# Splitting the Gelu out of the FFN route step on the Scalar engine, with its own schedule entry and semaphore

A Trainium2 kernel in raw Bass, reviewed for correctness before it was run.

## The reference

~~~python
import numpy as np
import jax
import jax.numpy as jnp
def _softmax(x, axis=-1):
    return jax.nn.softmax(x, axis=axis)
def _gelu(x):
    return jax.nn.gelu(x, approximate=True)
def _silu(x):
    return jax.nn.silu(x)
def _sigmoid(x):
    return jax.nn.sigmoid(x)
def _layernorm(x, axis=-1, eps=1e-05):
    m = jnp.mean(x, axis=axis, keepdims=True)
    v = jnp.var(x, axis=axis, keepdims=True)
    return (x - m) / jnp.sqrt(v + eps)
def _scatter_add(tgt, idx, src, axis=0):
    return tgt.at[idx].add(src)
def _segment_sum(src, seg, n):
    return jax.ops.segment_sum(src, seg, n)
kernel_name = 'mk_decoder_preln_d1_seqx_r2_4d025f'
def setup_inputs(seed: int=0):
    np.random.seed(seed)
    _w = jnp.asarray
    def _rec_inputs():
        import jax
        import jax.numpy as jnp
        _rk = jax.random.key(seed)
        x = 0.0002417 + 0.9998 * jax.random.normal(jax.random.fold_in(_rk, 1), (32, 224, 512), jnp.float32)
        _lenS = 224 - jax.random.randint(jax.random.fold_in(_rk, 7), (32,), 0, max(1, 224 // 4) + 1, jnp.int32)
        _lenS2 = 750 - jax.random.randint(jax.random.fold_in(_rk, 8), (32,), 0, max(1, 750 // 4) + 1, jnp.int32)
        _ctx_1024P = jax.random.normal(jax.random.fold_in(_rk, 11), (32, 16, 512), jnp.float32)
        _ctx_1024c = jax.random.dirichlet(jax.random.fold_in(_rk, 511), 0.3 * jnp.ones((16,), jnp.float32), (32, 750))
        _ctx_1024t = jnp.einsum('bsk,bkd->bsd', _ctx_1024c, _ctx_1024P)
        _ctx_1024t = _ctx_1024t * jax.lax.rsqrt(jnp.mean(jnp.square(_ctx_1024t)) + 1e-12) * 0.953939
        ctx_1024 = 7.22013e-05 + 1.00017 * (_ctx_1024t + 0.3 * jax.random.normal(jax.random.fold_in(_rk, 611), (32, 750, 512), jnp.float32))
        return (x, ctx_1024)
    x, ctx_1024 = _rec_inputs()
    def _L0_attn_setup():
        import jax, jax.numpy as jnp
        import numpy as np
        NUM_HEADS = 16
        key = jax.random.key(seed)
        ks = jax.random.split(key, 6)
        B, S, D = (2, 1024, 512)
        x = jax.random.normal(ks[0], (B, S, D), dtype=jnp.float32)
        s = 1.0 / np.sqrt(D)
        Wq = jax.random.normal(ks[1], (D, D), dtype=jnp.float32) * s
        Wk = jax.random.normal(ks[2], (D, D), dtype=jnp.float32) * s
        Wv = jax.random.normal(ks[3], (D, D), dtype=jnp.float32) * s
        Wff = jax.random.normal(ks[4], (D, D), dtype=jnp.float32) * s
        bff = jax.random.normal(ks[5], (D,), dtype=jnp.float32) * 0.01
        return {'x': x, 'Wq': Wq, 'Wk': Wk, 'Wv': Wv, 'Wff': Wff, 'bff': bff}
    _L0_attn_all = _L0_attn_setup()
    _L0_attn_in = {k: v for k, v in _L0_attn_all.items() if k in ('Wq', 'Wk', 'Wv', 'Wff', 'bff')}
    del _L0_attn_all
    def _L0_xattn_setup():
        import jax, jax.numpy as jnp
        import numpy as np
        D_MODEL = 512
        B, S = (4, 1024)
        key = jax.random.key(seed)
        ks = jax.random.split(key, 10)
        s = 1.0 / np.sqrt(D_MODEL)
        return {'k': jax.random.normal(ks[0], (B, S, D_MODEL), jnp.float32), 'v': jax.random.normal(ks[1], (B, S, D_MODEL), jnp.float32), 'q': jax.random.normal(ks[2], (B, S, D_MODEL), jnp.float32), 'Wk': jax.random.normal(ks[3], (D_MODEL, D_MODEL), jnp.float32) * s, 'Wv': jax.random.normal(ks[4], (D_MODEL, D_MODEL), jnp.float32) * s, 'bv': jnp.zeros((D_MODEL,), jnp.float32), 'Wq': jax.random.normal(ks[5], (D_MODEL, D_MODEL), jnp.float32) * s, 'bq': jnp.zeros((D_MODEL,), jnp.float32), 'Wo': jax.random.normal(ks[6], (D_MODEL, D_MODEL), jnp.float32) * s, 'bo': jnp.zeros((D_MODEL,), jnp.float32)}
    _L0_xattn_all = _L0_xattn_setup()
    _L0_xattn_in = {k: v for k, v in _L0_xattn_all.items() if k in ('Wk', 'Wv', 'bv', 'Wq', 'bq', 'Wo', 'bo')}
    del _L0_xattn_all
    def _L0_ffn_setup():
        import math
        import jax, jax.numpy as jnp
        import numpy as np
        B, S, H, BOT, RD, N, K = (4, 1024, 512, 128, 48, 2048, 8)
        key = jax.random.key(seed)
        ks = jax.random.split(key, 12)
        hidden_states = jax.random.normal(ks[0], (B, S, H), jnp.float32)
        q_proj_w = jax.random.normal(ks[1], (BOT, H), jnp.float32) * (1.0 / math.sqrt(H))
        router_w = jax.random.normal(ks[2], (RD, BOT), jnp.float32) * (1.0 / math.sqrt(BOT))
        aux_keys = jax.random.normal(ks[3], (N, BOT), jnp.float32) * 0.01
        aux_values = jax.random.normal(ks[4], (N, H), jnp.float32) * 0.02
        reliability_mask = jax.random.uniform(ks[5], (N,), jnp.float32)
        unc_w1 = jax.random.normal(ks[6], (H // 4, H), jnp.float32) * (1.0 / math.sqrt(H))
        unc_b1 = jnp.zeros((H // 4,), jnp.float32)
        unc_w2 = jax.random.normal(ks[7], (1, H // 4), jnp.float32) * 0.02
        unc_b2 = jnp.zeros((1,), jnp.float32)
        gate_w1 = jnp.asarray(0.5, jnp.float32)
        gate_bias = jnp.asarray(-1.0, jnp.float32)
        return {'hidden_states': hidden_states, 'q_proj_w': q_proj_w, 'router_w': router_w, 'aux_keys': aux_keys, 'aux_values': aux_values, 'reliability_mask': reliability_mask, 'unc_w1': unc_w1, 'unc_b1': unc_b1, 'unc_w2': unc_w2, 'unc_b2': unc_b2, 'gate_w1': gate_w1, 'gate_bias': gate_bias}
    _L0_ffn_all = _L0_ffn_setup()
    _L0_ffn_in = {k: v for k, v in _L0_ffn_all.items() if k in ('q_proj_w', 'router_w', 'aux_keys', 'aux_values', 'reliability_mask', 'unc_w1', 'unc_b1', 'unc_w2', 'unc_b2', 'gate_w1', 'gate_bias')}
    del _L0_ffn_all
    return {'x': x, 'ctx_1024': ctx_1024, 'L0_attn_Wq': _L0_attn_in['Wq'], 'L0_attn_Wk': _L0_attn_in['Wk'], 'L0_attn_Wv': _L0_attn_in['Wv'], 'L0_attn_Wff': _L0_attn_in['Wff'], 'L0_attn_bff': _L0_attn_in['bff'], 'L0_xattn_Wk': _L0_xattn_in['Wk'], 'L0_xattn_Wv': _L0_xattn_in['Wv'], 'L0_xattn_bv': _L0_xattn_in['bv'], 'L0_xattn_Wq': _L0_xattn_in['Wq'], 'L0_xattn_bq': _L0_xattn_in['bq'], 'L0_xattn_Wo': _L0_xattn_in['Wo'], 'L0_xattn_bo': _L0_xattn_in['bo'], 'L0_ffn_q_proj_w': _L0_ffn_in['q_proj_w'], 'L0_ffn_router_w': _L0_ffn_in['router_w'], 'L0_ffn_aux_keys': _L0_ffn_in['aux_keys'], 'L0_ffn_aux_values': _L0_ffn_in['aux_values'], 'L0_ffn_reliability_mask': _L0_ffn_in['reliability_mask'], 'L0_ffn_unc_w1': _L0_ffn_in['unc_w1'], 'L0_ffn_unc_b1': _L0_ffn_in['unc_b1'], 'L0_ffn_unc_w2': _L0_ffn_in['unc_w2'], 'L0_ffn_unc_b2': _L0_ffn_in['unc_b2'], 'L0_ffn_gate_w1': _L0_ffn_in['gate_w1'], 'L0_ffn_gate_bias': _L0_ffn_in['gate_bias']}
def reference(x, ctx_1024, L0_attn_Wq, L0_attn_Wk, L0_attn_Wv, L0_attn_Wff, L0_attn_bff, L0_xattn_Wk, L0_xattn_Wv, L0_xattn_bv, L0_xattn_Wq, L0_xattn_bq, L0_xattn_Wo, L0_xattn_bo, L0_ffn_q_proj_w, L0_ffn_router_w, L0_ffn_aux_keys, L0_ffn_aux_values, L0_ffn_reliability_mask, L0_ffn_unc_w1, L0_ffn_unc_b1, L0_ffn_unc_w2, L0_ffn_unc_b2, L0_ffn_gate_w1, L0_ffn_gate_bias):
    import jax
    import jax.numpy as jnp
    def _L0_attn_ref(x, Wq, Wk, Wv, Wff, bff):
        import jax, jax.numpy as jnp
        import numpy as np
        NUM_HEADS = 16
        B, S, D = x.shape
        H = NUM_HEADS
        Dh = D // H
        q = x @ Wq.T * (1.0 / jnp.sqrt(jnp.asarray(D, x.dtype)))
        k = x @ Wk.T
        v = x @ Wv.T
        q = q.reshape(B, S, H, Dh)
        k = k.reshape(B, S, H, Dh)
        v = v.reshape(B, S, H, Dh)
        scores = jnp.einsum('bqhd,bkhd->bhqk', q, k)
        attn = jax.nn.softmax(scores, axis=-1)
        out = jnp.einsum('bhqk,bkhd->bqhd', attn, v).reshape(B, S, D)
        return out @ Wff.T + bff
    def _L0_xattn_ref(k, v, q, Wk, Wv, bv, Wq, bq, Wo, bo):
        import jax, jax.numpy as jnp
        import numpy as np
        D_MODEL = 512
        B, S = (4, 1024)
        kp = jnp.einsum('bsd,ed->bse', k, Wk)
        vp = jnp.einsum('bsd,ed->bse', v, Wv) + bv
        qp = jnp.einsum('bsd,ed->bse', q, Wq) + bq
        scale = 1.0 / jnp.sqrt(jnp.float32(kp.shape[-1]))
        scores = jnp.einsum('bqd,bkd->bqk', qp, kp) * scale
        probs = jax.nn.softmax(scores, axis=-1)
        ctx = jnp.einsum('bqk,bkd->bqd', probs, vp)
        return jnp.einsum('bqd,ed->bqe', ctx, Wo) + bo
    def _L0_ffn_ref(hidden_states, q_proj_w, router_w, aux_keys, aux_values, reliability_mask, unc_w1, unc_b1, unc_w2, unc_b2, gate_w1, gate_bias):
        import math
        import jax, jax.numpy as jnp
        import numpy as np
        B, S, H, BOT, RD, N, K = (4, 1024, 512, 128, 48, 2048, 8)
        query = jnp.einsum('bsh,dh->bsd', hidden_states, q_proj_w)
        rq = jnp.einsum('bsd,rd->bsr', query, router_w)
        rk = jnp.einsum('nd,rd->nr', aux_keys, router_w)
        scores = jnp.einsum('bsr,nr->bsn', rq, rk) / math.sqrt(RD)
        scores = scores + reliability_mask[None, None, :]
        top_scores, top_idx = jax.lax.top_k(scores, K)
        mean = hidden_states.mean(axis=-1, keepdims=True)
        variance = ((hidden_states - mean) ** 2).mean(axis=-1)
        log_var = jnp.log1p(variance)
        normalized_var = log_var / (log_var.mean() + 1e-06)
        h1 = jax.nn.gelu(jnp.einsum('bsh,fh->bsf', hidden_states, unc_w1) + unc_b1, approximate=False)
        learned = (jnp.einsum('bsf,of->bso', h1, unc_w2) + unc_b2)[..., 0]
        uncertainty = jnp.clip(normalized_var * 0.5 + jax.nn.sigmoid(learned) * 2.5, 0.0, 5.0)
        gate = jax.nn.sigmoid(gate_w1 * uncertainty + gate_bias)
        w = jax.nn.softmax(top_scores, axis=-1)
        v = aux_values[top_idx]
        agg = jnp.einsum('bsk,bskh->bsh', w, v)
        out = hidden_states + gate[..., None] * agg
        return out
    x = x + _L0_attn_ref(_layernorm(x, axis=-1), L0_attn_Wq, L0_attn_Wk, L0_attn_Wv, L0_attn_Wff, L0_attn_bff)
    x = x + _L0_xattn_ref(ctx_1024, ctx_1024, _layernorm(x, axis=-1), L0_xattn_Wk, L0_xattn_Wv, L0_xattn_bv, L0_xattn_Wq, L0_xattn_bq, L0_xattn_Wo, L0_xattn_bo)
    x = x + _L0_ffn_ref(_layernorm(x, axis=-1), L0_ffn_q_proj_w, L0_ffn_router_w, L0_ffn_aux_keys, L0_ffn_aux_values, L0_ffn_reliability_mask, L0_ffn_unc_w1, L0_ffn_unc_b1, L0_ffn_unc_w2, L0_ffn_unc_b2, L0_ffn_gate_w1, L0_ffn_gate_bias)
    return x
_drawn_inputs = setup_inputs
def setup_inputs(seed=0):
    import zlib
    import numpy as np
    out = dict(_drawn_inputs(seed))
    spreads = {'L0_xattn_bv': (0.0, 0.1),
     'L0_xattn_bq': (0.0, 0.45),
     'L0_xattn_bo': (0.0, 0.1),
     'L0_ffn_unc_b1': (0.0, 0.8)}
    factors = {'L0_attn_Wq': 3.088,
     'L0_attn_Wk': 3.016,
     'L0_attn_bff': 6.089,
     'L0_ffn_q_proj_w': 8.0,
     'L0_ffn_router_w': 8.0,
     'L0_ffn_aux_keys': 8.0,
     'L0_ffn_aux_values': 8.0,
     'L0_ffn_unc_w1': 8.0,
     'L0_ffn_unc_w2': 8.0}
    for name, (base, spread) in spreads.items():
        noise = np.random.default_rng([zlib.crc32(name.encode()), seed]).standard_normal(out[name].shape)
        drawn = base * np.exp(spread * noise) if base else spread * noise
        out[name] = jnp.asarray(drawn.astype(out[name].dtype))
    for name, factor in factors.items():
        out[name] = (out[name] * factor).astype(out[name].dtype)
    return out
~~~

## The kernel before

This version passed the check below.

Parts that the change does not touch are left out, as marked.

~~~python
from contextlib import ExitStack
import concourse.bass as bass
from concourse import mybir
F32 = mybir.dt.float32
F32R = mybir.dt.float32r
U32 = mybir.dt.uint32
ALL = slice(None)
ALU = mybir.AluOpType
ACT = mybir.ActivationFunctionType
AX_X = mybir.AxisListType.X
AX_XY = mybir.AxisListType.XY
P = 128
B, S, D = 32, 224, 512
C = D // P
T, R = 2, S // 2
H = 16
DH = D // H
HB = P // DH
NB = H // HB
SK = 750
KC = 6
KP = SK // KC
HK = SK // 2
N, K8, RD = 2048, 8, 48
BOT = 128
LO = 64
RS = LO + RD
RK = RS + 1
KG = 2
SLOTS = 2
PARTS = K8 // KG
CHUNKS = T * PARTS
BANK = 512
EPS = 1e-5
BANKS = {"A": 4, "X": 2, "F": 2}
ORDER = (
    ("A", "score", 0), ("N", "stat", 0), ("A", "share", 0), ("X", "enter", 0), ("X", "enter", 1), ("A", "qk", 2),
    ("G", "gather", 1), ("N", "root", 0), ("X", "stat", 0), ("X", "root", 0), ("X", "norm", 0), ("A", "value", 0),
    ("N", "spread", 0), ("X", "turn", 0), ("F", "stat", 0), ("G", "sum", 2), ("A", "prob", 0), ("F", "root", 0),
    ("F", "norm", 0), ("X", "query", 0), ("G", "sum", 3), ("A", "score", 1), ("G", "gather", 2), ("F", "turn", 0),
    ("A", "share", 1), ("X", "score", 0), ("A", "qk", 3), ("G", "sum", 4), ("X", "score", 1), ("N", "center", 0),
    ("F", "route", 0), ("X", "prob", 0), ("A", "mix", 0), ("A", "prob", 1), ("F", "learn", 0), ("F", "score", 0),
    ("G", "sum", 5), ("A", "mix", 1), ("X", "prob", 1), ("F", "score", 1), ("A", "score", 2), ("F", "top", 0),
    ("G", "gather", 3), ("A", "share", 2), ("X", "mix", 0), ("X", "mix", 1), ("G", "sum", 6), ("A", "prob", 2),
    ("F", "score", 2), ("A", "score", 3), ("G", "sum", 7), ("X", "out", 0), ("F", "score", 3), ("A", "share", 3),
    ("X", "out", 1), ("A", "mix", 2), ("A", "prob", 3), ("F", "top", 1), ("F", "gather", 0), ("Q", "qk", 0),
    ("R", "load", 0), ("F", "sum", 0), ("Q", "qk", 1), ("A", "mix", 3), ("R", "bias", 0), ("F", "sum", 1),
)
LAST = (
    ("G", "gather", 1, 29), ("Z", "load", 14, 31), ("X", "enter", 0, 31), ("X", "enter", 1, 31),
    ("Z", "load", 11, 31), ("X", "stat", 0, 31), ("X", "root", 0, 31), ("X", "norm", 0, 31), ("X", "turn", 0, 31),
    ("Z", "load", 16, 31), ("Z", "load", 10, 31), ("X", "query", 0, 31), ("F", "stat", 0, 30), ("F", "root", 0, 30),
    ("F", "norm", 0, 30), ("G", "sum", 2, 29), ("F", "turn", 0, 30), ("G", "sum", 3, 29), ("G", "gather", 2, 29),
    ("Z", "load", 17, 31), ("X", "score", 0, 31), ("Z", "load", 6, 31), ("F", "route", 0, 30), ("Z", "load", 2, 31),
    ("Z", "load", 3, 31), ("Z", "load", 0, 31), ("G", "sum", 4, 29), ("X", "score", 1, 31), ("F", "learn", 0, 30),
    ("Z", "load", 9, 31), ("G", "sum", 5, 29), ("G", "gather", 3, 29), ("F", "score", 0, 30), ("Z", "load", 4, 31),
    ("X", "prob", 0, 31), ("F", "score", 1, 30), ("X", "prob", 1, 31), ("G", "sum", 6, 29), ("Z", "load", 7, 31),
    ("F", "top", 0, 30), ("F", "score", 2, 30), ("X", "mix", 0, 31), ("G", "sum", 7, 29), ("F", "gather", 0, 30),
    ("Z", "load", 8, 31), ("Z", "load", 1, 31), ("X", "mix", 1, 31), ("Z", "load", 18, 31), ("F", "score", 3, 30),
    ("Z", "load", 12, 31), ("F", "top", 1, 30), ("Z", "load", 15, 31), ("G", "sum", 0, 30), ("X", "out", 0, 31),
    ("X", "out", 1, 31), ("G", "sum", 1, 30), ("G", "gather", 1, 30), ("F", "stat", 0, 31), ("F", "root", 0, 31),
    ("F", "norm", 0, 31), ("Z", "load", 5, 31), ("Z", "log", 0, 31), ("Z", "gate", 0, 31), ("Z", "load", 13, 31),
    ("G", "sum", 2, 30), ("Z", "scale", 0, 31), ("Z", "scale", 1, 31), ("G", "sum", 3, 30), ("G", "gather", 2, 30),
    ("Z", "scale", 2, 31), ("F", "turn", 0, 31), ("F", "route", 0, 31), ("G", "sum", 4, 30), ("Z", "load", 25, 31),
    ("Z", "scale", 3, 31), ("Z", "scale", 4, 31), ("Z", "scale", 5, 31), ("F", "learn", 0, 31), ("G", "sum", 5, 30),
    ("G", "gather", 3, 30), ("Z", "scale", 6, 31), ("Z", "gate", 1, 31), ("F", "score", 0, 31), ("F", "score", 1, 31),
    ("F", "top", 0, 31), ("Z", "load", 28, 31), ("Z", "scale", 7, 31), ("Z", "load", 19, 31), ("Z", "scale", 8, 31),
    ("Z", "load", 27, 31), ("G", "sum", 6, 30), ("Z", "load", 21, 31), ("Z", "load", 23, 31), ("F", "score", 2, 31),
    ("Z", "scale", 9, 31), ("Z", "load", 22, 31), ("Z", "scale", 10, 31), ("G", "sum", 7, 30), ("F", "gather", 0, 31),
    ("F", "score", 3, 31), ("F", "top", 1, 31), ("Z", "scale", 11, 31), ("Z", "load", 20, 31), ("Z", "scale", 12, 31),
    ("Z", "scale", 13, 31), ("Z", "scale", 14, 31), ("G", "sum", 0, 31), ("G", "sum", 1, 31), ("G", "gather", 1, 31),
    ("Z", "scale", 15, 31), ("G", "sum", 2, 31), ("Z", "scale", 16, 31), ("G", "sum", 3, 31), ("G", "gather", 2, 31),
    ("G", "sum", 4, 31), ("Z", "scale", 17, 31), ("Z", "scale", 18, 31), ("Z", "scale", 19, 31), ("G", "sum", 5, 31),
    ("G", "gather", 3, 31), ("Z", "scale", 20, 31), ("Z", "load", 24, 31), ("Z", "scale", 21, 31),
    ("Z", "scale", 22, 31), ("Z", "scale", 23, 31), ("Z", "scale", 24, 31), ("G", "sum", 6, 31),
    ("Z", "load", 26, 31), ("Z", "scale", 25, 31), ("Z", "scale", 26, 31), ("Z", "scale", 27, 31),
    ("Z", "scale", 28, 31), ("Z", "scale", 29, 31), ("G", "sum", 7, 31), ("Z", "scale", 30, 31),
    ("Z", "scale", 31, 31),
)
FILLS = {("A", "qk"): 1, ("A", "value"): 2 * T, ("A", "score"): HB, ("A", "prob"): 2 * T,
         ("A", "mix"): 1,
         ("X", "enter"): 1, ("X", "turn"): 2, ("X", "query"): 2, ("X", "score"): 2, ("X", "prob"): 2,
         ("X", "mix"): 1, ("X", "out"): 1,
         ("F", "turn"): 2, ("F", "route"): 1, ("F", "learn"): 1, ("F", "score"): 2}
EXTRA_PREC = ((("N", "stat", 0), ("F", "turn", 0)), (("N", "stat", 0), ("X", "prob", 0)), (("X", "enter", 1), ("N", "center", 0)),
              (("N", "center", 0), ("A", "mix", 0)))
FIRST = (("N", "stat", 0), ("N", "root", 0), ("N", "spread", 0), ("W", "mean", 0), ("N", "center", 0), ("W", "split", 0),
         ("W", "mean", 1), ("W", "mean", 2), ("W", "split", 1), ("W", "split", 2), ("W", "keys", 0),
         ("W", "keys", 1), ("Q", "qk", 0), ("Q", "qk", 1), ("W", "keys", 2))
SETUP = {0: (("W", "keys", 3),),
         1: (("W", "router", 0), ("W", "route", 0), ("W", "m2", 0),),
         5: (("W", "m2", 1), ("W", "wff", 0), ("W", "m2", 2),),
         8: (("W", "m2", 3), ("W", "cb", 0), ("W", "m1", 0),),
# ... lines 94 to 96 left out
FILL = {}
JOBS = {"A": 0, "X": 0, "F": 0}
# ... lines 99 to 103 left out
N_STEPS, A_STEPS, X_STEPS, F_STEPS, G_STEPS = 3, 8, 5, 5, 12
MOMENTS = 3
def build(nc, x, ctx, attn_wq_t, attn_wk_t, attn_wv_t, attn_wff_t, attn_bff, x_wk, x_wv, x_bv, x_wq, x_bq,
# ... lines 107 to 109 left out
    with stack:
        def sb(name, shape, dt=F32):
            return stack.enter_context(nc.sbuf_tensor(name, shape, dt))
        def sem(name):
            return stack.enter_context(nc.semaphore(name))
        agg_dram = nc.dram_tensor("agg_scratch", [B, S, D], F32).ap()
        moments_dram = nc.dram_tensor("moments_scratch", [B, R, T], F32).ap()
        cb_dram = nc.dram_tensor("cb_scratch", [1, D], F32).ap()
# ... lines 118 to 127 left out
        rk = sb("rk", [RK, N], F32R)
        routeT = sb("routeT", [P, C, RS])
        unc1T = sb("unc1T", [P, C, BOT])
        ident = sb("ident", [P, P])
# ... lines 132 to 167 left out
        pxT = pT[0:KP, :, :]
        xnfT = pT[:, 0:C, :]
        xmax = sb("xmax", [R, T])
        xsum = sb("xsum", [R, T, 2])
        xrec = sb("xrec", [R, T])
        x2 = sb("x2", [R, T, D])
        rq = (sb("rq_hi", [RK, S], F32R), sb("rq_lo", [RK, S], F32R))
        sc = sb("sc", [P, N])
        h1 = sc[0:BOT, 0:S]
        top = sb("top", [R, T, K8])
        ntop = sb("ntop", [R, T])
# ... lines 179 to 195 left out
        psA = stack.enter_context(nc.psum_tensor("psA", [P, BANKS["A"], BANK], F32))
        psX = stack.enter_context(nc.psum_tensor("psX", [P, BANKS["X"], BANK], F32))
        psF = stack.enter_context(nc.psum_tensor("psF", [P, BANKS["F"], BANK], F32))
# ... lines 199 to 206 left out
        split = sem("split")
        look_up_loaded = sem("look_up_loaded")
        setup_full, setup_drained = sem("setup_full"), sem("setup_drained")
        const_step, const_ready = sem("const_step"), sem("const_ready")
        small_step, setup_hi, keys_split = sem("small_step"), sem("setup_hi"), sem("keys_split")
        waited = sem("waited")
        x_loaded, xt_loaded, xr_loaded, ctx_loaded, cxT_loaded = (sem(f"{n}_loaded") for n in ("x", "xt", "xr", "ctx", "cxT"))
        moments_stored, moments_spread, cb_stored = sem("moments_stored"), sem("moments_spread"), sem("cb_stored")
        xt_scaled, xT_split, xr_biased = sem("xt_scaled"), sem("xT_split"), sem("xr_biased")
        x1_normed, x1_biased = sem("x1_normed"), sem("x1_biased")
        rooted = {s: sem(f"{s}_rooted") for s in "NXF"}
        var_step, var_taken = sem("var_step"), sem("var_taken")
        x2_normed, base_ready, base_stored = sem("x2_normed"), sem("base_ready"), sem("base_stored")
        a_maxed, a_exped, a_shared, x_maxed = sem("a_maxed"), sem("a_exped"), sem("a_shared"), sem("x_maxed")
        sc_searched, top_ready, top_exped = sem("sc_searched"), sem("top_ready"), sem("top_exped")
        gathered = [sem(f"gathered{k}") for k in range(SLOTS)]
        summed, agg_stored = sem("summed"), sem("agg_stored")
        xT_hi, qk_hi, rq_hi, uT_hi, oT_hi = (sem(f"{n}_hi") for n in ("xT", "qk", "rq", "uT", "oT"))
        m2_hi, wff_hi, wff_split = sem("m2_hi"), sem("wff_hi"), sem("wff_split")
        small_loaded, mask_loaded = sem("small_loaded"), sem("mask_loaded")
        steps = {s: sem(f"dve_step_{s}") for s in "NAXFG"}
        log_done, lsum_spread, mean_full = sem("log_done"), sem("lsum_spread"), sem("mean_full")
        tail_step, gate_ready = sem("tail_step"), sem("gate_ready")
        logit_done, clip_ready = sem("logit_done"), sem("clip_ready")
        def wait(eng, s, value):
            if not (isinstance(value, int) and value <= 0):
                eng.wait_ge(s, value)
        def apart(eng):
            eng.sem_inc(waited, 1)
        def bank(s, j):
            return ps[s][:, j % banks[s], :]
        def spare(n):
            return (psX, psF)[n // 2 % 2][:, n % 2, :]
        def nth(s, j, b):
            return jobs[s] // banks[s] * b + j // banks[s]
        def head_job(k, h):
            first = FILL["A", "score", k]
            return first + (h - first) % HB
        def wait_free(eng, s, j, b):
            wait(eng, drained[s][j % banks[s]], nth(s, j, b))
        def wait_full(eng, s, j, b):
            wait(eng, full[s][j % banks[s]], nth(s, j, b) + 1)
        def wait_drained(eng, s, j, b):
            wait(eng, drained[s][j % banks[s]], nth(s, j, b) + 1)
        def with_setup():
            n = 0
# ... lines 253 to 301 left out
        CENTERED = 3
        KEYED, ROUTED = CENTERED + 4, CENTERED + 5
        WEIGHED, BIASED = ROUTED + 4, ROUTED + 5
        FOLDED, FILLED = BIASED + 4, BIASED + 5
        SMALL, LOOK_UPS = 8, 4
# ... lines 307 to 317 left out
        LATE = len(late)
        DIRECT, WHOLE = B - 3, B - 2
        base = {WHOLE: base30, WHOLE + 1: x2}
        GATED = (slice(0, T * (B - 1)), slice(T * (B - 1), T * B))
# ... lines 322 to 328 left out
        def _(sp):
# ... lines 330 to 365 left out
            def next_ctx(b, part):
                if part == 0 or (isinstance(b, int) and b == B - 1):
                    return
                wait_full(sp, "X", FILL["X", "mix", 1], b)
                if not (isinstance(b, int) and b + 3 >= B):
                    load_x(b + 3)
# ... lines 372 to 377 left out
            def spread_moments(b, _):
                sp.wait_ge(moments_stored, 16 * (b + 1))
                wait(sp, xt_scaled, b)
                sp.dma_start(spread[:, :], row(moments_dram, b).rearrange("r t -> (r t)").partition_broadcast(P))\
                    .then_inc(moments_spread, 16)
# ... lines 383 to 410 left out
            def load_agg(_, n):
# ... lines 412 to 418 left out
                elif k < 13:
                    wait_full(sp, "A", FILL["A", "mix", NB - 1], B - 1)
                elif k < 17:
                    wait_drained(sp, "X", FILL["X", "enter", 1], B - 1)
# ... lines 423 to 426 left out
                elif k < 24:
                    wait_full(sp, "X", FILL["X", "mix", 1], B - 1)
                else:
                    wait_drained(sp, "X", FILL["X", "out", 1], B - 1)
# ... lines 431 to 442 left out
        def _(pool):
# ... lines 444 to 453 left out
            nc.gpsimd.memset(rq[1][:, :].bitcast(F32), 0.0)
            nc.gpsimd.memset(rq[0][:, :].bitcast(F32), 1.0).then_inc(const_ready, 1)
            def bias_x(b, _):
                pool.wait_ge(xr_loaded, 16 * (b + 1))
# ... lines 458 to 465 left out
            def add_base(b, _):
                pool.wait_ge(x2_normed, b + 1)
                dst = x2
                if isinstance(b, int) and b >= WHOLE:
                    dst = base[b]
                    wait_full(pool, "A", FILL["A", "mix", NB - 1], B - 1)
                nc.gpsimd.tensor_tensor(dst[:, :, :], x2[:, :, :], xnf[:, :, :], ALU.add).then_inc(base_ready, 1)
                nc.gpsimd.tensor_tensor(var_part[:, :], mv["F"][:, :, 1], rstd["F"][:, :], ALU.mult).then_inc(var_step, 1)
                pool.wait_ge(var_step, b + 1)
                nc.gpsimd.tensor_tensor(columns(var_all, b), var_part[:, :], rstd["F"][:, :], ALU.mult).then_inc(var_taken, 1)
            def norm_root(s):
                def step(b, _):
                    pool.wait_ge(steps[s], per_batch[s] * b + MOMENTS)
                    if s == "N":
                        wait(pool, moments_stored, 16 * b)
                    apart(pool)
                    nc.gpsimd.tensor_tensor(rstd[s][:, :], ve[s][:, :], power[:, :], ALU.pow).then_inc(rooted[s], 1)
                return step
            def gather(b, c):
                t, part = divmod(c, PARTS)
                pool.wait_ge(sc_searched, T * b + t + 1)
                wait(pool, summed, CHUNKS * b + c + 1 - SLOTS)
                apart(pool)
                for k in range(KG):
# ... lines 490 to 511 left out
        def _(act):
# ... lines 513 to 517 left out
            act.dma_start(rwT[:, 0:RD], router_w_t).then_inc(look_up_loaded, 16)
            act.dma_start(rwT[:, LO:RS], router_w_t).then_inc(look_up_loaded, 16)
            act.dma_start(qw, q_proj_w).then_inc(look_up_loaded, 16)
            act.dma_start(unc1T[:, :, :], unc_w1_t.rearrange("(c p) f -> p c f", p=P)).then_inc(look_up_loaded, 16)
# ... lines 522 to 532 left out
            def copy_out(s, j, b, dst, src):
                wait_full(act, s, j, b)
                nc.scalar.copy(dst, src).then_inc(drained[s][j % banks[s]], 1)
            def chunks(s, j):
                return bank(s, j)[:, 0:2 * S].rearrange("p (c s) -> p c s", c=2)
            def moments_taken(b):
                outside = isinstance(b, int) and b >= B
                act.wait_ge(steps["N"], N_STEPS * B if outside else N_STEPS * b + 1)
            def turn(s, name, dst):
                def step(b, _):
                    if s == "F":
# ... lines 544 to 548 left out
            def center_hi(b, _):
                act.wait_ge(xt_scaled, b + 1)
                wait_full(act, "A", max(FILL["A", "value", 0] + 2 * T - 1, FILL["A", "qk", NB - 1]), b - 1)
                nc.scalar.copy(xT[0][:, :, :], centered[:, :, :]).then_inc(xT_hi, 1)
            def qk(b, k):
                j = FILL["A", "qk", k]
                wait_full(act, "A", j, b)
                nc.scalar.copy(qkT[0][:, k % 2, :], bank("A", j)[:, 0:2 * S]).then_inc(qk_hi, 1)
            def value(b, _):
                for t in range(T):
# ... lines 559 to 562 left out
            def exp_scores(b, k):
                if k >= 1:
                    wait_full(act, "A", FILL["A", "prob", k - 1] + 2 * T - 1, b)
                for t in range(T):
                    for h in range(HB):
                        if t == 0 and h % 2 == 0:
                            act.wait_ge(a_maxed, 2 * NB * b + 2 * k + h // 2 + 1)
                        last = nc.scalar.activation(pa[:, t, h, :], psA[0:R, h, t * S:(t + 1) * S], ACT.Exp,
                                                    bias=nmax[:, k % 2, h, t:t + 1], accum_out=rsum[:, k, t, h:h + 1])
                        if t == T - 1:
                            last.then_inc(drained["A"][h], 1)
                    if t < T - 1:
                        last.then_inc(a_exped, 1)
            def probs_turned(b, k):
                for t in range(T):
                    for c in range(T):
                        j = FILL["A", "prob", k] + T * t + c
                        copy_out("A", j, b, paT[:, c, :, t * R:(t + 1) * R],
                                 bank("A", j)[0:R, 0:HB * R].rearrange("p (h q) -> p h q", h=HB))
            def mixed(b, k):
                j = FILL["A", "mix", k]
                wait_full(act, "A", j, b)
                nc.scalar.copy(oT[0][:, k, :], bank("A", j)[:, 0:S]).then_inc(oT_hi, 1)
            def query(b, _):
                for j in range(2):
# ... lines 588 to 591 left out
                    for k in range(2):
                        c = 2 * j + k
                        last = nc.scalar.activation(gT[:, c, :], bank("X", job)[:, k * S:(k + 1) * S],
                                                    ACT.Identity, bias=gb[:, c:c + 1])
                    last.then_inc(drained["X"][job % banks["X"]], 1)
            def x_exp(b, t):
                if t == 0:
                    wait(act, base_ready, b)
                act.wait_ge(x_maxed, T * b + t + 1)
                for j in range(2):
                    job = FILL["X", "score", t] + j
                    nc.scalar.activation(px[:, t, j * HK:(j + 1) * HK], bank("X", job)[0:R, 0:HK], ACT.Exp,
                                         bias=xmax[:, t:t + 1], accum_out=xsum[:, t, j:j + 1])\
                        .then_inc(drained["X"][job % banks["X"]], 1)
            def x_probs_turned(b, t):
                if t == 0:
                    moments_taken(b + 2)
                j = FILL["X", "prob", t]
                copy_out("X", j, b, pxT[:, 0:3, t * R:(t + 1) * R],
                         bank("X", j)[0:KP, 0:3 * R].rearrange("p (j q) -> p j q", j=3))
            def x_mixed(b, part):
                j = FILL["X", "mix", part]
                wait_full(act, "X", j, b)
                nc.scalar.copy(uT[0][:, 2 * part:2 * part + 2, :], chunks("X", j)).then_inc(uT_hi, 1)
            def route(b, _):
                j = FILL["F", "route", 0]
                wait(act, sc_searched, T * b)
                if isinstance(b, int) and b == 0:
                    act.wait_ge(const_ready, 3)
                wait_full(act, "F", j, b)
                nc.scalar.copy(rq[0][0:RD, :], bank("F", j)[0:RD, 0:S])
                nc.scalar.copy(rq[0][LO:RS, :], bank("F", j)[LO:RS, 0:S])
                nc.scalar.activation(h1, bank("F", j)[:, S:2 * S], ACT.Gelu, bias=b1c[:, 0:1]).then_inc(rq_hi, 1)
            def f_score(b, part):
                t, half = divmod(part, 2)
                if half == 0:
                    wait(act, sc_searched, T * b + t)
                for n in (2 * half, 2 * half + 1):
                    j = FILL["F", "score", part] + n % 2
                    copy_out("F", j, b, sc[0:R, n * BANK:(n + 1) * BANK], bank("F", j)[0:R, :])
            def f_top(b, t):
                act.wait_ge(top_ready, T * b + t + 1)
                wait(act, summed, CHUNKS * (b - 1) + PARTS * (t + 1))
                nc.scalar.activation(wt[:, t, :], top[:, t, :], ACT.Exp, bias=ntop[:, t:t + 1],
                                     accum_out=wsum[:, t:t + 1]).then_inc(top_exped, 1)
            def split_hi(_, n):
                act.wait_ge(setup_drained, n + 1)
                for c in range(C):
                    nc.scalar.activation((wqT, wkT, wvT)[n][0][:, c, :], staged[n][:, c, :], ACT.Copy,
                                         scale=float(D) ** -0.5 if n == 0 else 1.0).then_inc(setup_hi, 1)
                if n == 2:
                    act.wait_ge(small_loaded, 16 * SMALL)
            def wff_hi_half(*_):
                act.wait_ge(wff_loaded, 16)
                act.wait_ge(keys_split, 2)
                nc.scalar.copy(wffT[0][:, :, :], wff).then_inc(wff_hi, 1)
            def m2_hi_half(_, c):
                act.wait_ge(setup_full, ROUTED + c + 1)
                nc.scalar.copy(m2[0][:, c, :], spare(ROUTED + c)).then_inc(m2_hi, 1)
            def log_var(*_):
                act.wait_ge(var_taken, B)
                nc.scalar.activation(var_all[:, :], var_all[:, :], ACT.Ln, bias=1.0, accum_out=lsum[:, :])\
                    .then_inc(log_done, 1)
            def logits(_, part):
                cols = gate[:, GATED[part]]
                wait_drained(act, "F", FILL["F", "learn", 0], B - 2 + part)
                nc.scalar.activation(cols, cols, ACT.Sigmoid, bias=b2c[:, 0:1]).then_inc(logit_done, 1)
                act.wait_ge(clip_ready, 2 * part + 2)
                nc.scalar.activation(cols, cols, ACT.Sigmoid, scale=gwc[:, 0:1], bias=gbc[:, 0:1]).then_inc(gate_ready, 1)
            def scale(_, n):
                if n >= WHOLE:
                    return
                if n < DIRECT:
                    act.wait_ge(late_loaded[n % LATE], 16 * (n // LATE + 1))
                else:
                    act.wait_ge(summed, CHUNKS * (n + 1))
                act.wait_ge(gate_ready, 1)
                for t in range(T):
                    last = nc.scalar.activation(late_tile[n][:, t, :], late_tile[n][:, t, :], ACT.Copy,
                                                scale=gate[:, T * n + t:T * n + t + 1])
                last.then_inc(scaled, 1)
            pipeline(act, {("Z", "log"): log_var, ("Z", "gate"): logits, ("Z", "scale"): scale,
                           ("W", "split"): split_hi, ("W", "wff"): wff_hi_half, ("W", "m2"): m2_hi_half, ("N", "center"): center_hi, ("A", "mix"): mixed,
                           ("A", "qk"): qk, ("Q", "qk"): qk, ("A", "value"): value, ("A", "score"): exp_scores, ("A", "prob"): probs_turned,
                           ("X", "turn"): turn("X", "turn", xnxT), ("X", "query"): query,
                           ("X", "score"): x_exp, ("X", "prob"): x_probs_turned, ("X", "mix"): x_mixed,
                           ("F", "turn"): turn("F", "turn", xnfT), ("F", "route"): route, ("F", "score"): f_score,
                           ("F", "top"): f_top})
        @block.vector
        def _(dve):
            count = {}
            def mark(s, ins):
                ins.then_inc(steps[s], 1)
                count[s] += 1
            def settle(s, b):
                dve.wait_ge(steps[s], per_batch[s] * b + count[s])
            def statistics(s, b, src):
                count[s] = 0
                for t in range(T):
                    last = nc.vector.bn_stats(stats[s][:, t, :], src[:, t, :])
                mark(s, last)
                settle(s, b)
                apart(dve)
                if s == "F":
                    wait(dve, var_taken, b)
                    apart(dve)
                for t in range(T):
# ... lines 699 to 717 left out
            def x_norm(b, _):
                wait_full(dve, "X", FILL["X", "prob", 1] + 1, b - 1)
                norm("X", b, x1, xnx, x1_normed)
            def f_stat(b, _):
# ... lines 722 to 724 left out
            def f_norm(b, _):
                if isinstance(b, int) and b == B - 1:
                    wait_full(dve, "X", FILL["X", "prob", 1] + 1, b)
                else:
                    wait_full(dve, "X", FILL["X", "turn", 0] + 1, b + 1)
                wait(dve, base_ready, b)
                norm("F", b, x2, xnf, x2_normed)
            def lo(dst, src, hi):
# ... lines 733 to 794 left out
            def x_out(b, t):
                if t == 0:
# ... lines 797 to 804 left out
                    else:
                        wait(dve, base_stored, 16 * b)
                j = FILL["X", "out", t]
                wait_full(dve, "X", j, b)
                nc.vector.scalar_tensor_tensor(x2[:, t, :], bank("X", j)[0:R, :], xrec[:, t:t + 1], x1[:, t, :],
                                               ALU.mult, ALU.add).then_inc(drained["X"][j % banks["X"]], 1)
            def route(b, _):
                j = FILL["F", "route", 0]
                dve.wait_ge(rq_hi, b + 1)
                lo(rq[1][0:RD, :], bank("F", j)[0:RD, 0:S], rq[0][0:RD, :]).then_inc(drained["F"][j % banks["F"]], 1)
            def learn(b, _):
                j = FILL["F", "learn", 0]
                wait_full(dve, "F", j, b)
                nc.vector.tensor_copy(columns(gate, b), bank("F", j)[0:R, 0:T]).then_inc(drained["F"][j % banks["F"]], 1)
            def f_top(b, t):
# ... lines 820 to 824 left out
                nc.vector.tensor_scalar(ntop[:, t:t + 1], top[:, t, 0:1], -1.0, None, ALU.mult).then_inc(top_ready, 1)
                nc.vector.max_index(idx[:, t, :], top[:, t, :], sc[0:R, :]).then_inc(sc_searched, 1)
                assert t == 0 or count["F"] == F_STEPS
            def g_sum(b, c):
# ... lines 829 to 831 left out
                if part == 0:
# ... lines 833 to 837 left out
                    if isinstance(b, int) and b >= DIRECT:
                        wait_full(dve, "A", FILL["A", "mix", NB - 1], B - 1)
                    else:
                        wait(dve, agg_stored, 16 * (T * b + t))
                else:
                    dve.wait_ge(summed, CHUNKS * b + c)
# ... lines 844 to 877 left out
            def router_split(*_):
# ... lines 879 to 881 left out
                dve.wait_ge(keys_split, 1)
                lo(rk[LO:RK, :], rk32[LO:RK, :], rk[LO:RK, :]).then_inc(keys_split, 1)
            def router_columns(*_):
                src = made_next()[:, 0:C * RD].rearrange("p (c r) -> p c r", c=C)
                nc.vector.tensor_copy(routeT[:, :, 0:RD], src)
                nc.vector.tensor_copy(routeT[:, :, LO:RS], src).then_inc(setup_drained, 1)
            def made_m2(_, c):
                dve.wait_ge(m2_hi, c + 1)
# ... lines 890 to 943 left out
        def _(pe):
# ... lines 945 to 955 left out
            def both(parts, *at):
                return tuple(part[at] for part in parts)
            def turn(s, name, src, ready):
                def step(b, _):
                    ready(b)
# ... lines 961 to 1015 left out
            def mixed(b, k):
                j = FILL["A", "mix", k]
                wait_drained(pe, "A", FILL["A", "prob", k] + 2 * T - 1, b)
                wait_free(pe, "A", j, b)
                for c in range(T):
# ... lines 1021 to 1024 left out
            def enter(b, t):
                if t == 0:
                    if isinstance(b, int) and b == 0:
                        pe.wait_ge(wff_split, 1)
                        pe.wait_ge(setup_drained, FILLED)
                    wait_drained(pe, "A", FILL["A", "mix", NB - 1], b)
                j = FILL["X", "enter", t]
                wait_free(pe, "X", j, b)
                filled("X", j, product3(bank("X", j)[0:R, :], [(both(oT, ALL, c, slice(t * R, (t + 1) * R)), both(wffT, ALL, c, ALL))
                                                               for c in range(C)]))
            def query(b, _):
                wait_drained(pe, "X", FILL["X", "turn", 0] + 1, b)
                for j in range(2):
                    job = FILL["X", "query", 0] + j
# ... lines 1039 to 1054 left out
            def x_probs(b, t):
                for j in range(2):
                    wait_drained(pe, "X", FILL["X", "score", t] + j, b)
                for j in range(2):
                    job = FILL["X", "prob", t] + j
                    wait_free(pe, "X", job, b)
                    for k in range(3):
# ... lines 1062 to 1064 left out
            def x_mix(b, part):
                if part == 0:
                    pe.wait_ge(ctx_loaded, 16 * 2 * (b + 1))
                    for j in range(2):
                        wait_drained(pe, "X", FILL["X", "prob", 1] + j, b)
                job = FILL["X", "mix", part]
                wait_free(pe, "X", job, b)
                for k in range(2):
                    i = 2 * part + k
                    last = product(bank("X", job)[:, k * S:(k + 1) * S],
                                   [(cxv[:, n, i * P:(i + 1) * P], pxT[:, n, :]) for n in range(KC)])
                filled("X", job, last)
            def x_out(b, t):
                if t == 0:
                    wait_drained(pe, "X", FILL["X", "mix", 1], b)
                job = FILL["X", "out", t]
                wait_free(pe, "X", job, b)
                filled("X", job, product3(bank("X", job)[0:R, :], [(both(uT, ALL, c, slice(t * R, (t + 1) * R)), both(m2, ALL, c, ALL))
                                                                   for c in range(C)]))
            def route(b, _):
                wait_drained(pe, "F", FILL["F", "turn", 0] + 1, b)
                j = FILL["F", "route", 0]
                wait_free(pe, "F", j, b)
                product(bank("F", j)[0:RS, 0:S], [(routeT[:, c, :], xnfT[:, c, :]) for c in range(C)])
                filled("F", j, product(bank("F", j)[:, S:2 * S], [(unc1T[:, c, :], xnfT[:, c, :]) for c in range(C)]))
            def learn(b, _):
                wait_drained(pe, "F", FILL["F", "route", 0], b)
                j = FILL["F", "learn", 0]
                wait_free(pe, "F", j, b)
                for t in range(T):
                    last = product(bank("F", j)[0:R, t:t + 1], [(h1[:, t * R:(t + 1) * R], w2c[:, :])])
                filled("F", j, last)
            def f_scores(b, part):
                if isinstance(b, int) and b == 0 and part == 0:
                    pe.wait_ge(keys_split, 2)
                t, half = divmod(part, 2)
                tile = slice(t * R, (t + 1) * R)
                for n in (2 * half, 2 * half + 1):
                    j = FILL["F", "score", part] + n % 2
                    cols = slice(n * BANK, (n + 1) * BANK)
                    wait_free(pe, "F", j, b)
                    filled("F", j, product(bank("F", j)[0:R, :],
                                           [(rq[0][:, tile], rk[:, cols]), (rq[1][:, tile], rk[:, cols])]))
            fills = [0]
            def place():
                wait(pe, setup_drained, fills[0] - 3)
                fills[0] += 1
                return spare(fills[0] - 1)
# ... lines 1113 to 1117 left out
            def router_key(_, n):
                if n == 0:
                    pe.wait_ge(const_ready, 3)
                    pe.wait_ge(keys_loaded, 16)
                    pe.wait_ge(look_up_loaded, 16 * LOOK_UPS)
                product(place()[0:RS, :], [(rwT, keysT[:, n * BANK:(n + 1) * BANK])]).then_inc(setup_full, 1)
            def router_columns(*_):
                dst = place()
# ... lines 1126 to 1150 left out
            pe.wait_ge(const_ready, 1)
            pipeline(pe, {("Z", "log"): log_mean, ("W", "mean"): mean_weight, ("W", "keys"): router_key, ("W", "route"): router_columns,
                          ("W", "m2"): make_m2,
                          ("W", "cb"): make_cb, ("W", "m1"): make_m1, ("W", "gb"): make_gb,
                          ("X", "turn"): turn("X", "turn", xnx, normed(x1_normed)),
                          ("F", "turn"): turn("F", "turn", xnf, normed(x2_normed)),
                          ("A", "qk"): qk, ("Q", "qk"): qk, ("A", "value"): value, ("A", "score"): scores,
                          ("A", "prob"): probs, ("A", "mix"): mixed, ("X", "enter"): enter,
# ... lines 1159 to 1161 left out
_INS = ['x', 'ctx_1024', 'L0_attn_Wq', 'L0_attn_Wk', 'L0_attn_Wv', 'L0_attn_Wff', 'L0_attn_bff', 'L0_xattn_Wk',
# ... lines 1163 to 1165 left out
_TURNED = ('L0_attn_Wq', 'L0_attn_Wk', 'L0_attn_Wv', 'L0_attn_Wff', 'L0_xattn_Wo', 'L0_ffn_router_w', 'L0_ffn_aux_keys',
           'L0_ffn_unc_w1')
def kernel(**inputs):
# ... lines 1169 to 1173 left out
    for name in _INS:
# ... lines 1175 to 1178 left out
        args.append(nc.dram_tensor(f"in_{name}", a.shape, mybir.dt.from_np(a.dtype), kind="ExternalInput").ap())
    a = np.asarray(inputs["ctx_1024"]).reshape(B, KP, KC, C, P).transpose(0, 4, 3, 2, 1)
    arrays["in_ctx_t"] = a = np.ascontiguousarray(a).reshape(B, P, C * SK)
    args.append(nc.dram_tensor("in_ctx_t", a.shape, mybir.dt.from_np(a.dtype), kind="ExternalInput").ap())
    a = np.asarray(inputs["x"]).reshape(B, S, C, P).transpose(0, 3, 2, 1)
    arrays["in_x_t"] = a = np.ascontiguousarray(a).reshape(B, P, C * S)
    args.append(nc.dram_tensor("in_x_t", a.shape, mybir.dt.from_np(a.dtype), kind="ExternalInput").ap())
    out = nc.dram_tensor("out", [B, S, D], F32, kind="ExternalOutput").ap()
# ... lines 1187 to 1189 left out
~~~

## The change

The Scalar engine's `route` step used to copy the router query out of PSUM, run the Gelu of the uncertainty branch, and only then release the Vector engine through `rq_hi`. The change signals `rq_hi` right after the two query copies. The Vector engine can then form the low half of the query without waiting for the Gelu. The Gelu becomes a schedule entry `("F", "gelu")` directly after each route, in `ORDER` and twice in `LAST`. It starts once the Vector engine has left the bank, and it announces `h1` to the Tensor engine through a new semaphore `h1_ready`.

~~~diff
--- before.py
+++ after.py
@@ -38,9 +38,9 @@
     ("G", "gather", 1), ("N", "root", 0), ("X", "stat", 0), ("X", "root", 0), ("X", "norm", 0), ("A", "value", 0),
     ("N", "spread", 0), ("X", "turn", 0), ("F", "stat", 0), ("G", "sum", 2), ("A", "prob", 0), ("F", "root", 0),
     ("F", "norm", 0), ("X", "query", 0), ("G", "sum", 3), ("A", "score", 1), ("G", "gather", 2), ("F", "turn", 0),
     ("A", "share", 1), ("X", "score", 0), ("A", "qk", 3), ("G", "sum", 4), ("X", "score", 1), ("N", "center", 0),
-    ("F", "route", 0), ("X", "prob", 0), ("A", "mix", 0), ("A", "prob", 1), ("F", "learn", 0), ("F", "score", 0),
+    ("F", "route", 0), ("F", "gelu", 0), ("X", "prob", 0), ("A", "mix", 0), ("A", "prob", 1), ("F", "learn", 0), ("F", "score", 0),
     ("G", "sum", 5), ("A", "mix", 1), ("X", "prob", 1), ("F", "score", 1), ("A", "score", 2), ("F", "top", 0),
     ("G", "gather", 3), ("A", "share", 2), ("X", "mix", 0), ("X", "mix", 1), ("G", "sum", 6), ("A", "prob", 2),
     ("F", "score", 2), ("A", "score", 3), ("G", "sum", 7), ("X", "out", 0), ("F", "score", 3), ("A", "share", 3),
     ("X", "out", 1), ("A", "mix", 2), ("A", "prob", 3), ("F", "top", 1), ("F", "gather", 0), ("Q", "qk", 0),
@@ -50,9 +50,9 @@
     ("G", "gather", 1, 29), ("Z", "load", 14, 31), ("X", "enter", 0, 31), ("X", "enter", 1, 31),
     ("Z", "load", 11, 31), ("X", "stat", 0, 31), ("X", "root", 0, 31), ("X", "norm", 0, 31), ("X", "turn", 0, 31),
     ("Z", "load", 16, 31), ("Z", "load", 10, 31), ("X", "query", 0, 31), ("F", "stat", 0, 30), ("F", "root", 0, 30),
     ("F", "norm", 0, 30), ("G", "sum", 2, 29), ("F", "turn", 0, 30), ("G", "sum", 3, 29), ("G", "gather", 2, 29),
-    ("Z", "load", 17, 31), ("X", "score", 0, 31), ("Z", "load", 6, 31), ("F", "route", 0, 30), ("Z", "load", 2, 31),
+    ("Z", "load", 17, 31), ("X", "score", 0, 31), ("Z", "load", 6, 31), ("F", "route", 0, 30), ("F", "gelu", 0, 30), ("Z", "load", 2, 31),
     ("Z", "load", 3, 31), ("Z", "load", 0, 31), ("G", "sum", 4, 29), ("X", "score", 1, 31), ("F", "learn", 0, 30),
     ("Z", "load", 9, 31), ("G", "sum", 5, 29), ("G", "gather", 3, 29), ("F", "score", 0, 30), ("Z", "load", 4, 31),
     ("X", "prob", 0, 31), ("F", "score", 1, 30), ("X", "prob", 1, 31), ("G", "sum", 6, 29), ("Z", "load", 7, 31),
     ("F", "top", 0, 30), ("F", "score", 2, 30), ("X", "mix", 0, 31), ("G", "sum", 7, 29), ("F", "gather", 0, 30),
@@ -60,9 +60,9 @@
     ("Z", "load", 12, 31), ("F", "top", 1, 30), ("Z", "load", 15, 31), ("G", "sum", 0, 30), ("X", "out", 0, 31),
     ("X", "out", 1, 31), ("G", "sum", 1, 30), ("G", "gather", 1, 30), ("F", "stat", 0, 31), ("F", "root", 0, 31),
     ("F", "norm", 0, 31), ("Z", "load", 5, 31), ("Z", "log", 0, 31), ("Z", "gate", 0, 31), ("Z", "load", 13, 31),
     ("G", "sum", 2, 30), ("Z", "scale", 0, 31), ("Z", "scale", 1, 31), ("G", "sum", 3, 30), ("G", "gather", 2, 30),
-    ("Z", "scale", 2, 31), ("F", "turn", 0, 31), ("F", "route", 0, 31), ("G", "sum", 4, 30), ("Z", "load", 25, 31),
+    ("Z", "scale", 2, 31), ("F", "turn", 0, 31), ("F", "route", 0, 31), ("F", "gelu", 0, 31), ("G", "sum", 4, 30), ("Z", "load", 25, 31),
     ("Z", "scale", 3, 31), ("Z", "scale", 4, 31), ("Z", "scale", 5, 31), ("F", "learn", 0, 31), ("G", "sum", 5, 30),
     ("G", "gather", 3, 30), ("Z", "scale", 6, 31), ("Z", "gate", 1, 31), ("F", "score", 0, 31), ("F", "score", 1, 31),
     ("F", "top", 0, 31), ("Z", "load", 28, 31), ("Z", "scale", 7, 31), ("Z", "load", 19, 31), ("Z", "scale", 8, 31),
     ("Z", "load", 27, 31), ("G", "sum", 6, 30), ("Z", "load", 21, 31), ("Z", "load", 23, 31), ("F", "score", 2, 31),
@@ -221,8 +221,9 @@
         sc_searched, top_ready, top_exped = sem("sc_searched"), sem("top_ready"), sem("top_exped")
         gathered = [sem(f"gathered{k}") for k in range(SLOTS)]
         summed, agg_stored = sem("summed"), sem("agg_stored")
         xT_hi, qk_hi, rq_hi, uT_hi, oT_hi = (sem(f"{n}_hi") for n in ("xT", "qk", "rq", "uT", "oT"))
+        h1_ready = sem("h1_ready")
         m2_hi, wff_hi, wff_split = sem("m2_hi"), sem("wff_hi"), sem("wff_split")
         small_loaded, mask_loaded = sem("small_loaded"), sem("mask_loaded")
         steps = {s: sem(f"dve_step_{s}") for s in "NAXFG"}
         log_done, lsum_spread, mean_full = sem("log_done"), sem("lsum_spread"), sem("mean_full")
@@ -614,15 +615,18 @@
                 wait_full(act, "X", j, b)
                 nc.scalar.copy(uT[0][:, 2 * part:2 * part + 2, :], chunks("X", j)).then_inc(uT_hi, 1)
             def route(b, _):
                 j = FILL["F", "route", 0]
-                wait(act, sc_searched, T * b)
                 if isinstance(b, int) and b == 0:
                     act.wait_ge(const_ready, 3)
                 wait_full(act, "F", j, b)
                 nc.scalar.copy(rq[0][0:RD, :], bank("F", j)[0:RD, 0:S])
-                nc.scalar.copy(rq[0][LO:RS, :], bank("F", j)[LO:RS, 0:S])
-                nc.scalar.activation(h1, bank("F", j)[:, S:2 * S], ACT.Gelu, bias=b1c[:, 0:1]).then_inc(rq_hi, 1)
+                nc.scalar.copy(rq[0][LO:RS, :], bank("F", j)[LO:RS, 0:S]).then_inc(rq_hi, 1)
+            def gelu(b, _):
+                j = FILL["F", "route", 0]
+                wait(act, sc_searched, T * b)
+                wait_drained(act, "F", j, b)
+                nc.scalar.activation(h1, bank("F", j)[:, S:2 * S], ACT.Gelu, bias=b1c[:, 0:1]).then_inc(h1_ready, 1)
             def f_score(b, part):
                 t, half = divmod(part, 2)
                 if half == 0:
                     wait(act, sc_searched, T * b + t)
@@ -674,9 +678,9 @@
                            ("W", "split"): split_hi, ("W", "wff"): wff_hi_half, ("W", "m2"): m2_hi_half, ("N", "center"): center_hi, ("A", "mix"): mixed,
                            ("A", "qk"): qk, ("Q", "qk"): qk, ("A", "value"): value, ("A", "score"): exp_scores, ("A", "prob"): probs_turned,
                            ("X", "turn"): turn("X", "turn", xnxT), ("X", "query"): query,
                            ("X", "score"): x_exp, ("X", "prob"): x_probs_turned, ("X", "mix"): x_mixed,
-                           ("F", "turn"): turn("F", "turn", xnfT), ("F", "route"): route, ("F", "score"): f_score,
+                           ("F", "turn"): turn("F", "turn", xnfT), ("F", "gelu"): gelu, ("F", "route"): route, ("F", "score"): f_score,
                            ("F", "top"): f_top})
         @block.vector
         def _(dve):
             count = {}
@@ -1088,8 +1092,9 @@
                 product(bank("F", j)[0:RS, 0:S], [(routeT[:, c, :], xnfT[:, c, :]) for c in range(C)])
                 filled("F", j, product(bank("F", j)[:, S:2 * S], [(unc1T[:, c, :], xnfT[:, c, :]) for c in range(C)]))
             def learn(b, _):
                 wait_drained(pe, "F", FILL["F", "route", 0], b)
+                pe.wait_ge(h1_ready, b + 1)
                 j = FILL["F", "learn", 0]
                 wait_free(pe, "F", j, b)
                 for t in range(T):
                     last = product(bank("F", j)[0:R, t:t + 1], [(h1[:, t * R:(t + 1) * R], w2c[:, :])])
~~~

## The check

The check is the build for the chip, then a run in the instruction-level simulator with its race detector on. The run must end, and the outputs must be finite and agree with the reference within bounds. The ways it can end:

A. it passes
B. a data race: two accesses to the same memory (SBUF, PSUM or DRAM) that nothing orders, a PSUM bank conflict among them
C. a semaphore race: a wait that different increments can meet, or an increment or clear that is not ordered with a wait and can change what the wait sees
D. deadlock or hang: instructions wait on each other for ever, whether the build finds the cycle, the simulator stops, or the run times out
E. NaN or inf turns up in an output or on the way
F. wrong values: finite, but they differ from the reference by more than the check allows
G. a read of memory that was never written or still holds another tile's data, or an access out of bounds
H. the build refuses the kernel: no space, an operand or instruction that the hardware rules do not allow, or a check of the builder such as low-precision accumulation
I. the chip stops the program with an error

## The review, before the run

**PSUM bank of the route job (highest risk).** The F jobs of a batch are turn 0–1, route 2, learn 3 and score 4–11. That is 12 jobs on two banks, six per bank per batch.
- Route sits on bank 0, and its drain brings `drained["F"][0]` to 6b+2.
- That drain is the Vector engine's `lo(rq[1][0:RD, :], ...)`, which now fires before the Gelu has read columns S:2S. The drain therefore no longer means that the bank is free.
- The next write to bank 0 is score job 4, whose `wait_free` asks only for 6b+2 and does not cover the Gelu.
- What covers it is Tensor engine program order. `learn` comes before score 0 and now has `pe.wait_ge(h1_ready, b + 1)`. Learn itself writes job 3, bank 1.
- The order route, gelu, learn, score 0 holds in `ORDER` and in `LAST` for batches 30 and 31. Closed.

**Bank collision between Scalar and Vector.** The Vector engine reads the bank after `rq_hi`, which follows both copies. The Gelu reads it after `wait_drained(act, "F", j, b)`, which follows the Vector read. The two never overlap.

**`rq[0]` and `rq[1]` written again.** `route` lost `wait(act, sc_searched, T * b)`, which also kept the previous batch's score matmuls away from `rq`.
- `wait_full(act, "F", j, b)` remains. The route product follows every score matmul of b-1 in the in-order Tensor stream.
- The Scalar engine has also already waited for all eight score jobs of b-1 in `f_score`.
- The Vector write of `rq[1]` inherits this through `rq_hi`. Closed.

**`h1`, which aliases `sc`.** The Vector search of batch b-1 reads `sc`, and the Gelu still waits `sc_searched` ≥ 2b before writing. The learn matmul reads after `h1_ready`. `f_score` overwrites the area only after score job 4 is full, and the Tensor engine issues that job after learn. Closed.

**`xnfT`, which aliases `pxT`.** The Scalar engine writes `pxT` in `x_probs_turned`, after `route` has waited for the full job. Both products that read `xnfT` are complete by then. Unchanged.

**Semaphore counts.** `rq_hi` and `h1_ready` each get one increment per batch against b+1. On `drained["F"][0]`, turn brings 6b+1 (Scalar) and route brings 6b+2 (Vector). The next increment is score 4 (Scalar), after learn and so after the Gelu. Only the Vector increment can meet the new wait at 6b+2. For b=0 the `sc_searched` wait is skipped, as before.

**Increment coverage.** `rq_hi` on the second copy also stands for the first copy on the same engine. The old code relied on the same thing.

**Deadlock.** The Scalar engine now stalls for the Vector engine's `route`, which is one schedule position earlier and waits only on `rq_hi`, already issued.
- The visible Vector work ahead of it depends on earlier positions or earlier batches.
- Learn waits for a Gelu placed before it. The shared order stays topological, in the tail too.

**Schedule tables.** `("F", "gelu")` has no entry in `FILLS`, like `("F", "stat")`, so job numbers stay the same. It uses no Vector steps, so `F_STEPS` holds. Only the Scalar dispatch table needs the name, since entries such as `("Z", "load")` are already absent from other engines' tables. If the `SETUP` keys counted raw `ORDER` indices, some weight work might move one place. Every engine would see the same move, and F does not run in that first pass.

**Legality and numerics.** Two waits before an activation already occur in `x_exp`, and three before a matmul in `x_probs`. Operands, dtypes and arithmetic are identical.

**Least trust.** The early drain of bank 0, whose safety rests on learn standing between route and score 0 on the Tensor engine.

A 90%, B 4%, C 1%, D 3%, E 0.3%, F 0.7%, G 0.3%, H 0.5%, I 0.2%
Forecast: A.

## The result

The version passed the check.

## An earlier try

An earlier version of this change failed with a data race:

~~~text
PsumBankConflict: PSUM bank conflict (core 0): DVE READ(psF) and the earlier Activation READ(psF) both use PSUM bank 6, partitions 0-31, and nothing orders them: the earlier instruction is Activation instruction #215 and engine DVE is only synchronized with Activation instructions through #214. Two engines may not access one 2048-byte PSUM bank within the same 32-partition quadrant at the same time, reads included and whether or not their bytes overlap (here partitions 0-127 on Activation and 0-47 on DVE): the bank is one single-ported RAM per partition and the hardware does not arbitrate. On trn2 the NEFF runs to completion and NRT reports TRAINIUM_NC_ERROR_TYPE_PSUM_COLLISION (NRT_EXEC_COMPLETED_WITH_ERR, code 1004), a colliding read can return corrupted data and a colliding Activation or DVE write is mostly dropped; measured for every pairing of a PE write, an Activation read or write and a DVE read or write in one block, clean across quadrants and across banks. Order the two with a semaphore wait, or put them on different banks. (neuron-cc's scheduler fences such pairs, in a pass concourse does not run; Tile serializes the accesses to each PSUM bank.)
[cut]
~~~

From that version to this one:

~~~diff
--- before.py
+++ after.py
@@ -618,19 +618,19 @@
                 j = FILL["F", "route", 0]
                 if isinstance(b, int) and b == 0:
                     act.wait_ge(const_ready, 3)
                 wait_full(act, "F", j, b)
                 nc.scalar.copy(rq[0][0:RD, :], bank("F", j)[0:RD, 0:S])
                 nc.scalar.copy(rq[0][LO:RS, :], bank("F", j)[LO:RS, 0:S]).then_inc(rq_hi, 1)
             def gelu(b, _):
                 j = FILL["F", "route", 0]
                 wait(act, sc_searched, T * b)
-                wait_full(act, "F", j, b)
+                wait_drained(act, "F", j, b)
                 nc.scalar.activation(h1, bank("F", j)[:, S:2 * S], ACT.Gelu, bias=b1c[:, 0:1]).then_inc(h1_ready, 1)
             def f_score(b, part):
                 t, half = divmod(part, 2)
                 if half == 0:
                     wait(act, sc_searched, T * b + t)
                 for n in (2 * half, 2 * half + 1):
                     j = FILL["F", "score", part] + n % 2
                     copy_out("F", j, b, sc[0:R, n * BANK:(n + 1) * BANK], bank("F", j)[0:R, :])
             def f_top(b, t):
~~~

## Which parts matter

Each of these was run through the same check:

- the change without its part at lines 618 to 618 (from `wait(act, sc_searched, T * b)`) of the kernel before: passed the check

## Why

The change opens a new overlap. Once the second copy carries `.then_inc(rq_hi, 1)`, the Vector engine may read the route job's bank while the Scalar engine still has the Gelu to read from it. Before the change `rq_hi` sat on the Gelu itself, so the Vector read always came last.

**The bank, Scalar against Vector.** The line that decides is `wait_drained(act, "F", j, b)` in `gelu`.
- `FILLS` gives twelve F jobs a batch: two turn, one route, one learn and eight score. On two banks that is six per bank. With the route as job 2, `nth` is 6b+1 and the wait asks for 6b+2.
- The increment to 6b+2 hangs on the Vector engine's `lo(rq[1][0:RD, :], ...)`, so the Gelu starts after that read.

The earlier try shows what a small slip does here. It had `wait_full(act, "F", j, b)` in the same place. `route` had already met that same wait on the same engine, so it ordered nothing new.

The tool reported a DVE read of partitions 0-47 against an Activation read of 0-127 in PSUM bank 6. Partitions 0-47 fit `bank("F", j)[0:RD, 0:S]` with `RD` 48, and 0-127 fits `bank("F", j)[:, S:2 * S]`. The two reads share no columns, and that does not help: the skill page "PSUM — Partial Sum Buffer" says that reads by two engines on one bank and quadrant collide wherever they fall in the bank. The only edit from that try to this version is the one wait.

**The same bank, Scalar against Tensor.** `drained` now means that the Vector engine has left, not that the Gelu has. Score job 4 is the next writer of the bank, and its `wait_free` asks only for 6b+2. It is held by Tensor program order: `learn` stands before the first score entry in `ORDER` and in both places in `LAST`, and it has `pe.wait_ge(h1_ready, b + 1)`.

Leaving that wait out could let `learn` read `h1` before the Gelu wrote it, and let the score product write the bank under the Gelu's read (not run).

**`h1` inside `sc`.** The Vector search of the batch before reads `sc`. `gelu` keeps `wait(act, sc_searched, T * b)`, so the write comes after both of its searches. In this version `wait_drained(act, "F", j, b)` points the same way, since the Vector engine's `route` stands after the previous batch's `max_index` in its own order; no run dropped the `sc_searched` wait from `gelu`.

**`rq` written again.** `route` lost its `sc_searched` wait. `wait_full(act, "F", j, b)` still stands there. The route product follows the previous batch's score products in the Tensor stream, and `f_score` had waited for those products to be full. The run that kept the wait in `route` passed too. So the part at line 618 is not what makes the version correct; the shown version also passes without the wait.

**Progress.** The Scalar engine at `gelu` waits for the Vector engine at `route`, one entry earlier in the shared order. As printed, that Vector step itself waits only on `rq_hi`, which the Scalar engine has already sent; the Vector work before it stands earlier in the order.

**Not settled.** `pipeline` and the numbering in `FILL` are in lines left out, so the job numbers are inferred from `FILLS` and the order of entries. Bank 6 in the report agrees with them, as `psF` follows four banks of `psA` and two of `psX`. No run removed the `h1_ready` wait or the `sc_searched` wait from `gelu`, and nothing shown tells whether the change gains time.

## On a chip

The pass shows that the two reads of the route bank are ordered by a semaphore, which is what a chip needs, since the PSUM page says the hardware neither arbitrates nor stalls on a collision. It leaves open the Gelu's accuracy on silicon, because the check runs in the instruction-level simulator. It also leaves open any gain in time, on which nothing is shown.

## The review in hindsight

The forecast was right, and the step that decided it was the paragraph on the collision: "The Gelu reads it after `wait_drained(act, "F", j, b)`, which follows the Vector read." The earlier try failed exactly where that line was still `wait_full`.

The review also saw the side effect: "The drain therefore no longer means that the bank is free." It found the cover in Tensor program order and `h1_ready`, with the counts 6b+1 and 6b+2.

It named the early drain as the place of least trust, while the try that broke did so at the Scalar and Vector reads, which it closed in three sentences. In this version those reads have a wait between them, so the ranking is not shown to be wrong. Both places come under the letter B.

## What to carry to other kernels

When a signal moves to an earlier instruction, list every later access that the old position also covered: here the Gelu's read of the bank and its write of `h1`. For each one, check what still orders it: a wait, or a wait that stands earlier in the program order of the engine that makes the conflicting access. One wait may cover several, as `h1_ready` does here. Two engines that only read one PSUM bank in the same 32-partition quadrant still need an order, even on disjoint columns, and a wait that the same engine has already met adds none. When a drain semaphore comes to mean less than it did, check what holds the next writer of that bank.
